# A change to a kernel

A Trainium2 kernel in raw Bass. Each change is traced through the code before it is run; then its result is given, and at the end why.

## The inputs

From the reference program:

~~~python
kernel_name = 'mk_recurrent_d2_jaxref_r8_5a5467'
~~~

The reference program's inputs, by name, type and shape:

~~~text
L0_attn_x: float32 [4, 256, 256]
L0_attn_wq: float32 [256, 256]
L0_attn_bq: float32 [256]
L0_attn_wk: float32 [256, 64]
L0_attn_bk: float32 [64]
L0_attn_wv: float32 [256, 64]
L0_attn_bv: float32 [64]
L0_attn_wo: float32 [256, 256]
L0_attn_bo: float32 [256]
L0_ffn_W_up: float32 [1024, 256]
L0_ffn_b_up: float32 [1024]
L0_ffn_W_down: float32 [128, 1024]
L0_ffn_b_down: float32 [128]
L0_ffn_W_q: float32 [1024, 128]
L0_ffn_keys: float32 [8, 45, 2, 64]
L0_ffn_down_embed: float32 [2048, 128]
L0_ffn_up_embed: float32 [2048, 256]
L1_attn_Wq: float32 [256, 256]
L1_attn_Wkv: float32 [256, 128]
L1_attn_Wo: float32 [256, 256]
L1_attn_bo: float32 [256]
L1_ffn_weight: int8 [256, 256]
L1_ffn_w_scale: float32 [256, 1]
L1_ffn_bias: float32 [256]
~~~

## The kernel

This version passes the check below. Parts that the changes do not touch are left out, as marked.

~~~python
import concourse.bass as bass
from concourse import mybir
from concourse.alu_op_type import AluOpType as ALU
from contextlib import ExitStack
F32 = mybir.dt.float32
BF16 = mybir.dt.bfloat16
F16 = mybir.dt.float16
I32 = mybir.dt.int32
U32 = mybir.dt.uint32
I8 = mybir.dt.int8
ACT = mybir.ActivationFunctionType
AX = mybir.AxisListType
P = 128
B, S, D = 4, 256, 256
# ... lines 15 to 26 left out
CLEARED_FROM = 64
# ... lines 28 to 55 left out
PE_PLAN = """
# ... lines 57 to 68 left out
    max0:1.28 max0:1.29 max0:1.30 max0:1.31 keep:2.0 norm1:0.0 add:0.23 qkv1:0.0 turnq:0.0 nm0:1.0 add:0.24 sim:2.0 sc0:1.0
    sc0:1.1 sc0:1.2 quant:0.0 sim:2.1 sc0:1.3 add:0.25 pv0:1.0 pv0:1.1 sc0:1.4 sc0:1.5 sc0:1.6 max1:0.0 sc0:1.7 max1:0.1 pv0:1.2
    sc0:1.8 pv0:1.3 sc0:1.9 sc0:1.10 max1:0.2 sc0:1.11 max1:0.3 pv0:1.4 sc0:1.12 pv0:1.5 sc0:1.13 sc0:1.14 max1:0.4 sc0:1.15
    pv0:1.6 sc0:1.16 add:0.26 pv0:1.7 sc0:1.17 sc0:1.18 sc0:1.19 max1:0.5 add:0.27 pv0:1.8 pv0:1.9 sc0:1.20 sc0:1.21 sc0:1.22
    max1:0.6 max1:0.7 sc0:1.23 max1:0.8 pv0:1.10 sc0:1.24 pv0:1.11 sc0:1.25 sc0:1.26 sc0:1.27 max1:0.9 max1:0.10 pv0:1.12
    pv0:1.13 add:0.28 sc0:1.28 sc0:1.29 sc0:1.30 max1:0.11 sc0:1.31 pv0:1.14 pv0:1.15 qkv0:2.0 add:0.29 nm1:0.0 ctx0:1.0 sc1:0.0
# ... lines 75 to 79 left out
    max0:2.31 keep:3.0 norm1:1.0 sim:3.0 add:0.40 nm0:2.0 qkv1:1.0 sc0:2.0 sc0:2.1 sc0:2.2 add:0.41 ctx1:0.0 sc0:2.3 pv0:2.0
# ... lines 81 to 83 left out
    sc0:2.28 max1:1.0 sc0:2.29 max1:1.1 pv0:2.13 sc0:2.30 pv0:2.14 sc0:2.31 max1:1.2 max1:1.3 add:0.45 pv0:2.15 max1:1.4
    qkv0:3.0 max1:1.5 ctx0:2.0 add:0.46 flip0:2.0 add:0.47 proj0:2.0 max1:1.6 max1:1.7 max0:3.0 max0:3.1 add:0.48 add:0.49
    max0:3.2 max0:3.3 max0:3.4 max0:3.5 max0:3.6 max0:3.7 add:0.50 max0:3.8 max0:3.9 max0:3.10 max0:3.11 max0:3.12 max0:3.13
    max0:3.14 add:0.51 max0:3.15 max1:1.8 max1:1.9 max0:3.16 max1:1.10 max1:1.11 max0:3.17 add:0.52 max0:3.18 max0:3.19
# ... lines 88 to 90 left out
    sc0:3.3 pv0:3.0 sc0:3.4 sc0:3.5 norm1:2.0 pv0:3.1 sc0:3.6 sc0:3.7 pv0:3.2 sc0:3.8 qkv1:2.0 add:0.56 pv0:3.3 sc0:3.9 sc0:3.10
    sc0:3.11 flip1:1.0 pv0:3.4 sc0:3.12 pv0:3.5 sc0:3.13 sc0:3.14 proj1:1.0 add:0.57 pv0:3.6 sc0:3.15 sc0:3.16 sc0:3.17 pv0:3.7
    sc0:3.18 add:0.58 sc0:3.19 pv0:3.8 sc0:3.20 sc0:3.21 max1:2.0 pv0:3.9 sc0:3.22 sc0:3.23 max1:2.1 pv0:3.10 sc0:3.24 sc0:3.25
    max1:2.2 pv0:3.11 add:0.59 pv0:3.12 sc0:3.26 sc0:3.27 sc0:3.28 max1:2.3 max1:2.4 sc0:3.29 max1:2.5 pv0:3.13 sc0:3.30
    pv0:3.14 sc0:3.31 max1:2.6 add:0.60 pv0:3.15 max1:2.7 max1:2.8 max1:2.9 max1:2.10 max1:2.11 turnq:2.0 add:0.61 ctx0:3.0
    nm1:2.0 quant:2.0 flip0:3.0 sc1:2.0 add:0.62 proj0:3.0 sc1:2.1 sc1:2.2 sc1:2.3 pv1:2.0 sc1:2.4 add:0.63 pv1:2.1 sc1:2.5
    sc1:2.6 sc1:2.7 pv1:2.2 sc1:2.8 pv1:2.3 sc1:2.9 sc1:2.10 sc1:2.11 pv1:2.4 norm1:3.0 pv1:2.5 qkv1:3.0 ctx1:2.0 flip1:2.0
    proj1:2.0 warm:3.0 max1:3.0 max1:3.1 max1:3.2 max1:3.3 max1:3.4 max1:3.5 max1:3.6 max1:3.7 max1:3.8 max1:3.9 max1:3.10 max1:3.11
# ... lines 99 to 101 left out
ACT_PLAN = """
    init:0.0 norm0:0.0 init:0.1 up:0.0 up:0.1 up:0.2 init:0.2 up:0.3 fold:0.0 down:0.0 sim:0.0 qkv0:0.0 texp:0.2 keep:0.0
    sim:0.1 texp:0.3 tanh:0.0 diag:0.0 tanh:0.1 texp:0.1 diag:0.1 tanh:0.2 diag:0.2 tanh:0.3 diag:0.3 tanh:0.4 diag:0.4
    norm0:1.0 tanh:0.5 diag:0.5 up:1.0 up:1.1 up:1.2 tanh:0.6 up:1.3 diag:0.6 tanh:0.7 diag:0.7 down:1.0 gate:0.0 tanh:0.8
    diag:0.8 tanh:0.9 diag:0.9 keep:1.0 tanh:0.10 nm0:0.0 sim:1.0 diag:0.10 sim:1.1 sc0:0.0 sc0:0.1 sc0:0.2 sc0:0.3 tanh:0.11
    sc0:0.4 sc0:0.5 sc0:0.6 diag:0.11 texp:1.0 sc0:0.7 sc0:0.8 sc0:0.9 sc0:0.10 sc0:0.11 tanh:0.12 sc0:0.12 sc0:0.13 sc0:0.14
    diag:0.12 sc0:0.15 tanh:0.13 sc0:0.16 sc0:0.17 diag:0.13 ev0:0.0 sc0:0.18 sc0:0.19 sc0:0.20 sc0:0.21 sc0:0.22 sc0:0.23
    texp:1.1 sc0:0.24 tanh:0.14 sc0:0.25 sc0:0.26 sc0:0.27 sc0:0.28 sc0:0.29 diag:0.14 sc0:0.30 sc0:0.31 tanh:0.15 diag:0.15
    ev0:0.1 qkv0:1.0 norm0:2.0 tanh:0.16 up:2.0 diag:0.16 up:2.1 flip0:0.0 tanh:0.17 up:2.2 diag:0.17 up:2.3 proj0:0.0 tanh:0.18
    gate:0.1 down:2.0 diag:0.18 tanh:0.19 diag:0.19 tanh:0.20 diag:0.20 tanh:0.21 diag:0.21 tanh:0.22 diag:0.22 tanh:0.23
    diag:0.23 keep:2.0 norm1:0.0 tanh:0.24 qkv1:0.0 diag:0.24 gate:1.0 turnq:0.0 nm0:1.0 tanh:0.25 sim:2.0 sc0:1.0 diag:0.25
    sc0:1.1 sc0:1.2 quant:0.0 sc0:1.3 sim:2.1 sc0:1.4 sc0:1.5 sc0:1.6 out1:0.0 sc0:1.7 sc0:1.8 tanh:0.26 sc0:1.9 sc0:1.10
    sc0:1.11 sc0:1.12 sc0:1.13 diag:0.26 sc0:1.14 sc0:1.15 tanh:0.27 texp:2.0 sc0:1.16 diag:0.27 ev0:1.0 sc0:1.17 sc0:1.18
    sc0:1.19 sc0:1.20 sc0:1.21 sc0:1.22 sc0:1.23 sc0:1.24 tanh:0.28 sc0:1.25 sc0:1.26 sc0:1.27 diag:0.28 sc0:1.28 tanh:0.29
    sc0:1.29 sc0:1.30 sc0:1.31 diag:0.29 ev0:1.1 qkv0:2.0 nm1:0.0 tanh:0.30 texp:2.1 sc1:0.0 sc1:0.1 sc1:0.2 diag:0.30 sc1:0.3
    tanh:0.31 flip0:1.0 sc1:0.4 diag:0.31 proj0:1.0 ev1:0.0 sc1:0.5 sc1:0.6 sc1:0.7 sc1:0.8 tanh:0.32 gate:1.1 diag:0.32 sc1:0.9
    sc1:0.10 sc1:0.11 tanh:0.33 ev1:0.1 diag:0.33 norm0:3.0 tanh:0.34 diag:0.34 up:3.0 up:3.1 tanh:0.35 up:3.2 diag:0.35 up:3.3
    tanh:0.36 diag:0.36 down:3.0 tanh:0.37 diag:0.37 tanh:0.38 diag:0.38 tanh:0.39 diag:0.39 gate:2.0 tanh:0.40 keep:3.0
    diag:0.40 norm1:1.0 sim:3.0 nm0:2.0 tanh:0.41 diag:0.41 qkv1:1.0 sc0:2.0 sc0:2.1 sc0:2.2 sc0:2.3 sc0:2.4 sc0:2.5 sc0:2.6
    sc0:2.7 texp:3.0 sc0:2.8 tanh:0.42 sc0:2.9 sc0:2.10 sc0:2.11 sc0:2.12 sc0:2.13 diag:0.42 sc0:2.14 sc0:2.15 tanh:0.43
    sc0:2.16 diag:0.43 sc0:2.17 sc0:2.18 sc0:2.19 ev0:2.0 sim:3.1 sc0:2.20 sc0:2.21 sc0:2.22 flip1:0.0 tanh:0.44 sc0:2.23
    sc0:2.24 sc0:2.25 diag:0.44 sc0:2.26 sc0:2.27 sc0:2.28 tanh:0.45 sc0:2.29 sc0:2.30 diag:0.45 sc0:2.31 ev0:2.1 tanh:0.46
    qkv0:3.0 texp:3.1 diag:0.46 tanh:0.47 diag:0.47 flip0:2.0 tanh:0.48 proj0:2.0 diag:0.48 tanh:0.49 gate:2.1 diag:0.49
    tanh:0.50 diag:0.50 tanh:0.51 diag:0.51 tanh:0.52 diag:0.52 nm1:1.0 tanh:0.53 diag:0.53 sc1:1.0 sc1:1.1 tanh:0.54 sc1:1.2
    sc1:1.3 diag:0.54 ev1:1.0 sc1:1.4 sc1:1.5 turnq:1.0 sc1:1.6 sc1:1.7 tanh:0.55 quant:1.0 sc1:1.8 diag:0.55 nm0:3.0 sc1:1.9
    sc1:1.10 sc1:1.11 out1:1.0 ev1:1.1 sc0:3.0 sc0:3.1 sc0:3.2 sc0:3.3 sc0:3.4 tanh:0.56 sc0:3.5 gate:3.0 norm1:2.0 sc0:3.6
    diag:0.56 sc0:3.7 sc0:3.8 qkv1:2.0 tanh:0.57 sc0:3.9 sc0:3.10 sc0:3.11 flip1:1.0 sc0:3.12 diag:0.57 sc0:3.13 sc0:3.14
    tanh:0.58 sc0:3.15 diag:0.58 sc0:3.16 sc0:3.17 ev0:3.0 sc0:3.18 sc0:3.19 sc0:3.20 sc0:3.21 tanh:0.59 sc0:3.22 sc0:3.23
    diag:0.59 sc0:3.24 sc0:3.25 sc0:3.26 sc0:3.27 sc0:3.28 tanh:0.60 sc0:3.29 diag:0.60 sc0:3.30 sc0:3.31 ev0:3.1 tanh:0.61
    diag:0.61 turnq:2.0 nm1:2.0 tanh:0.62 diag:0.62 quant:2.0 flip0:3.0 sc1:2.0 out1:2.0 tanh:0.63 proj0:3.0 sc1:2.1 diag:0.63
    sc1:2.2 sc1:2.3 sc1:2.4 ev1:2.0 gate:3.1 sc1:2.5 sc1:2.6 sc1:2.7 sc1:2.8 sc1:2.9 sc1:2.10 sc1:2.11 norm1:3.0 ev1:2.1
    qkv1:3.0 flip1:2.0 turnq:3.0 quant:3.0 nm1:3.0 out1:3.0 sc1:3.0 sc1:3.1 sc1:3.2 sc1:3.3 sc1:3.4 sc1:3.5 ev1:3.0 sc1:3.6
    sc1:3.7 sc1:3.8 sc1:3.9 sc1:3.10 sc1:3.11 ev1:3.1 flip1:3.0
"""
DVE_PLAN = """
    norm0:0.0 hs:0.0 hs:0.1 hs:0.2 hs:0.3 topv:0.2 topi:0.2 topp:0.2 topl:0.2 topv:0.3 topw:0.2 topi:0.3 topp:0.3 topl:0.3
    dots:0.0 split0:0.0 zs:0.0 topw:0.3 topv:0.1 acc:0.0 topi:0.1 dots:0.1 topp:0.1 zs:0.1 topl:0.1 acc:0.1 dots:0.2 max0:0.0
    max0:0.1 max0:0.2 zs:0.2 dots:0.3 acc:0.2 zs:0.3 max0:0.3 acc:0.3 max0:0.4 max0:0.5 max0:0.6 topw:0.1 dots:0.4 norm0:1.0
    zs:0.4 max0:0.7 acc:0.4 max0:0.8 dots:0.5 max0:0.9 zs:0.5 acc:0.5 hs:1.0 dots:0.6 hs:1.1 max0:0.10 hs:1.2 zs:0.6 max0:0.11
    hs:1.3 acc:0.6 max0:0.12 max0:0.13 dots:0.7 max0:0.14 zs:0.7 acc:0.7 max0:0.15 max0:0.16 mix:0.0 max0:0.17 max0:0.18
    dots:0.8 max0:0.19 max0:0.20 max0:0.21 zs:0.8 max0:0.22 acc:0.8 max0:0.23 max0:0.24 max0:0.25 dots:0.9 max0:0.26 max0:0.27
    max0:0.28 zs:0.9 max0:0.29 acc:0.9 max0:0.30 max0:0.31 nm0:0.0 dots:0.10 zs:0.10 acc:0.10 topv:1.0 topi:1.0 dots:0.11
    topp:1.0 zs:0.11 topl:1.0 acc:0.11 dots:0.12 topw:1.0 topv:1.1 zs:0.12 dots:0.13 acc:0.12 zs:0.13 topi:1.1 acc:0.13 topp:1.1
    dots:0.14 topl:1.1 zs:0.14 dots:0.15 acc:0.14 zs:0.15 topw:1.1 acc:0.15 norm0:2.0 dots:0.16 split0:1.0 over0:0.0 over0:0.1
    zs:0.16 acc:0.16 dots:0.17 hs:2.0 hs:2.1 zs:0.17 acc:0.17 hs:2.2 hs:2.3 res0:0.0 dots:0.18 mix:0.1 zs:0.18 acc:0.18 max0:1.0
    res0:0.1 max0:1.1 max0:1.2 dots:0.19 max0:1.3 max0:1.4 max0:1.5 zs:0.19 norm1:0.0 acc:0.19 dots:0.20 max0:1.6 max0:1.7
    max0:1.8 zs:0.20 max0:1.9 acc:0.20 max0:1.10 max0:1.11 max0:1.12 dots:0.21 max0:1.13 max0:1.14 max0:1.15 zs:0.21 max0:1.16
    acc:0.21 max0:1.17 max0:1.18 max0:1.19 dots:0.22 max0:1.20 max0:1.21 max0:1.22 zs:0.22 max0:1.23 acc:0.22 max0:1.24
    max0:1.25 max0:1.26 dots:0.23 max0:1.27 max0:1.28 max0:1.29 zs:0.23 max0:1.30 acc:0.23 max0:1.31 round1:0.0 dots:0.24
    mix:1.0 nm0:1.0 zs:0.24 acc:0.24 split1:0.0 dots:0.25 zs:0.25 acc:0.25 topv:2.0 out1:0.0 topi:2.0 dots:0.26 max1:0.0
    max1:0.1 topp:2.0 zs:0.26 dots:0.27 acc:0.26 zs:0.27 max1:0.2 acc:0.27 max1:0.3 max1:0.4 max1:0.5 topl:2.0 dots:0.28
    max1:0.6 max1:0.7 max1:0.8 zs:0.28 topw:2.0 acc:0.28 dots:0.29 max1:0.9 max1:0.10 topv:2.1 zs:0.29 max1:0.11 acc:0.29
    nm1:0.0 topi:2.1 dots:0.30 topp:2.1 split0:2.0 over0:1.0 over0:1.1 zs:0.30 dots:0.31 acc:0.30 zs:0.31 topl:2.1 acc:0.31
    res0:1.0 dots:0.32 mix:1.1 topw:2.1 zs:0.32 max0:2.0 acc:0.32 dots:0.33 norm0:3.0 zs:0.33 max0:2.1 acc:0.33 dots:0.34
    max0:2.2 res0:1.1 zs:0.34 max0:2.3 acc:0.34 norm1:1.0 dots:0.35 hs:3.0 hs:3.1 max0:2.4 zs:0.35 acc:0.35 hs:3.2 max0:2.5
    hs:3.3 dots:0.36 max0:2.6 zs:0.36 acc:0.36 dots:0.37 max0:2.7 max0:2.8 max0:2.9 zs:0.37 max0:2.10 acc:0.37 max0:2.11
    max0:2.12 max0:2.13 max0:2.14 dots:0.38 max0:2.15 max0:2.16 max0:2.17 zs:0.38 max0:2.18 acc:0.38 max0:2.19 max0:2.20
    max0:2.21 dots:0.39 max0:2.22 max0:2.23 max0:2.24 zs:0.39 max0:2.25 acc:0.39 max0:2.26 max0:2.27 max0:2.28 mix:2.0 dots:0.40
    max0:2.29 max0:2.30 max0:2.31 zs:0.40 nm0:2.0 acc:0.40 dots:0.41 topv:3.0 zs:0.41 topi:3.0 acc:0.41 topp:3.0 dots:0.42
    topl:3.0 zs:0.42 dots:0.43 acc:0.42 zs:0.43 over1:0.0 acc:0.43 over1:0.1 split1:1.0 dots:0.44 topw:3.0 topv:3.1 zs:0.44
    topi:3.1 acc:0.44 dots:0.45 fin1:0.0 zs:0.45 max1:1.0 acc:0.45 max1:1.1 max1:1.2 max1:1.3 round1:1.0 dots:0.46 max1:1.4
    topp:3.1 split0:3.0 over0:2.0 over0:2.1 zs:0.46 dots:0.47 acc:0.46 zs:0.47 max1:1.5 acc:0.47 dots:0.48 topl:3.1 zs:0.48
    max1:1.6 res0:2.0 acc:0.48 dots:0.49 max0:3.0 max0:3.1 mix:2.1 zs:0.49 max1:1.7 acc:0.49 res0:2.1 topw:3.1 dots:0.50
    max0:3.2 max0:3.3 zs:0.50 max0:3.4 acc:0.50 max0:3.5 max0:3.6 max0:3.7 dots:0.51 max0:3.8 max0:3.9 max0:3.10 zs:0.51
    max0:3.11 acc:0.51 max0:3.12 max0:3.13 max0:3.14 dots:0.52 max0:3.15 max1:1.8 max1:1.9 zs:0.52 max0:3.16 acc:0.52 max1:1.10
    max1:1.11 max0:3.17 nm1:1.0 max0:3.18 dots:0.53 max0:3.19 max0:3.20 zs:0.53 acc:0.53 max0:3.21 max0:3.22 max0:3.23 dots:0.54
    max0:3.24 max0:3.25 max0:3.26 zs:0.54 max0:3.27 acc:0.54 max0:3.28 max0:3.29 max0:3.30 max0:3.31 dots:0.55 nm0:3.0 zs:0.55
    acc:0.55 out1:1.0 norm1:2.0 dots:0.56 mix:3.0 over1:1.0 over1:1.1 zs:0.56 acc:0.56 dots:0.57 split1:2.0 zs:0.57 acc:0.57
# ... lines 170 to 176 stand in the diff
    x:0.0 weights:0.0 weights:0.1 weights:0.2 weights:0.3 ones:0.0 res:0.0 x:1.0 store0:0.0 stack0:0.0 x:2.0 x:3.0 store0:1.0
    stack0:1.0 res:1.0 store1:0.0 stack1:0.0 store0:2.0 stack0:2.0 res:2.0 store1:1.0 stack1:1.0 out:0.0 store0:3.0 stack0:3.0
    res:3.0 store1:2.0 stack1:2.0 out:1.0 store1:3.0 stack1:3.0 out:2.0 out:3.0
"""
PER_BATCH = {"norm0": 1, "up": CB // 2, "down": 1, "fold": 2, "sim": 2 * TT, "keep": 1, "qkv0": 2, "max0": H0, "nm0": 1,
             "ctx0": TT, "flip0": 1, "proj0": 1, "norm1": 1, "qkv1": 2, "turnq": 1, "quant": 1, "max1": UNITS[1], "nm1": 1,
             "ctx1": TT, "flip1": 1, "proj1": 1}
PER_CALL = dict({k: 1 for k in PER_BATCH}, fold=2, sim=2, qkv0=2, qkv1=2, ctx0=TT, ctx1=TT)
def pair_of(n):
    return n // 4, n % 4 // 2, n % 2
def quad_of(n):
    if n < QUADS[1]:
        return n, 0, 0
    k = n - QUADS[1]
    return 2 * (k // 4) + k % 2, 1, k % 4 // 2
def block_of(layer, a):
    n, first = (sum(1 for p, _ in PAIRS[layer] if p in of) for of in ((a,), range(a)))
    return slice(WIDTH[layer] * first, WIDTH[layer] * (first + n)), n
def read(plan):
    calls = []
    for word in plan.split():
        stage, at = word.split(":")
        b, n = at.split(".")
        calls.append((stage, int(b), int(n)))
    return calls
def before(calls, users):
    last, found = None, {}
    for call in calls:
        if call[0] in users:
            found[call], last = last, call
    return found
class Turns:
    def __init__(self, calls):
        self.bank, self.earlier, order = {}, {}, []
        for stage, b, n in calls:
            for k in range(PER_CALL.get(stage, 0)):
                use = stage, PER_BATCH[stage] * b + PER_CALL[stage] * n + k
                self.bank[use] = len(order) % TURNS
                self.earlier[use] = order[-TURNS] if len(order) >= TURNS else None
                order.append(use)
class Chain:
    def __init__(self, eng, sem):
        self.eng, self.sem, self.n = eng, sem, 0
    def mark(self, ins):
        self.n += 1
        ins.then_inc(self.sem, 1)
    def settle(self, but=0):
        self.eng.wait_ge(self.sem, self.n - but)
    def link(self, ins):
        self.mark(ins)
        self.settle()
def top_count(b, t):
    return 1 + max(n for n, (bb, k) in enumerate(TOPS) if bb == b and HEAD_SETS[k][0] == t)
def wait_from(eng, sem, value):
    if value > 0:
        eng.wait_ge(sem, value)
def build(nc, x, consts, w, tab, out):
    ctx = ExitStack()
    with ctx:
        def sb(name, shape, dt=F32):
            return ctx.enter_context(nc.sbuf_tensor(name, shape, dt))
        def pb(name, shape, dt=F32):
            return ctx.enter_context(nc.psum_tensor(name, shape, dt))
        def sem(name):
            return ctx.enter_context(nc.semaphore(name))
        def full(t):
            return t[tuple(slice(None) for _ in t.shape)]
        PE, ACTE, DVE, SP = read(PE_PLAN), read(ACT_PLAN), read(DVE_PLAN), read(SP_PLAN)
# ... lines 245 to 289 left out
        h2 = sb("h2", [P, 2, TT, PRIV])
        sims = sb("sims", [P, TT, 2, 2 * NH * NK])
        top = sb("top", [P, 2, FH, TOP])
        topi = sb("topi", [P, 2, FH, TOP], U32)
        topf = sb("topf", [P, 2, FH, TOP])
        best = sb("best", [P, FH, TOP])
        bestp = sb("bestp", [P, FH, TOP], U32)
        bestij = sb("bestij", [P, 2, FH, TOP], U32)
        bestf = sb("bestf", [P, 2, FH, TOP])
        hot = sb("hot", [P, 2 * FH, TOP, TOP])
        flat = hot[:, :, :, :].rearrange("p a b c -> p (a b c)")
        sums = flat[:, 0:FH * TOP * TOP].rearrange("p (h n) -> p h n", n=TOP * TOP)
        rest = flat[:, 0:(DC + 1) * S].rearrange("p (c t) -> p c t", t=S)
        zjunk = flat.rearrange("p (k n) -> p k n", n=PRIV)
        picked = sb("picked", [P, 2, FH * TOP])
        sdiff = sb("sdiff", [P, FH, TOP])
        sexp = sb("sexp", [P, FH, TOP])
        ssum = sb("ssum", [P, FH])
        wts = sb("wts", [P, 2, TT, FH, TOP])
        idx = sb("idx", [P, 2, TT, FH * TOP], I32)
        rows = sb("rows", [P, RING, TOP, ROW])
        wqf = rows[:, 0, :, :].rearrange("p k n -> p (k n)")[:, 0:2 * NH * PRIV].rearrange("p (c n) -> p c n", n=PRIV)
        keys = rows[:, 1, 0, :][:, 0:2 * NH * NK].rearrange("p (c k) -> p c k", k=NK)
        z = sb("z", [P, FACTORS, TOP])
        za = sb("za", [P, FACTORS, TOP])
        zt = sb("zt", [P, FACTORS, TOP])
        zs = sb("zs", [P, FACTORS, TOP])
        diag = sb("diag", [P, 2, ON_PE, P])
        acc = sb("acc", [P, 2, TT, D])
        mixed = sb("mixed", [P, D])
        gate0 = sb("gate0", [P, D])
        qk = sb("qk", [P, DC + 1, S])
        parts = sb("parts", [P, PARTS, DC + 1, S], BF16)
        stackq = [sb("stackq0", [P, H0, S], BF16), sb("stackq1", [P, H1, S], BF16)]
        stackk = [sb("stackk0", [P, KV0, S], BF16), sb("stackk1", [P, KV1, S], BF16)]
        scratchq = [nc.dram_tensor(f"scratchq{n}", (PARTS, P, DC, S), BF16, kind="Internal").ap() for n in range(2)]
        scratchk = [nc.dram_tensor(f"scratchk{n}", (PARTS, VD, S), BF16, kind="Internal").ap() for n in range(2)]
        v0 = sb("v0", [P, TT, (KV0 + 1) * WIN])
        v1 = sb("v1", [P, TT, KV1 * WIN])
        v0at = v0[:, :, 0:KV0 * WIN].rearrange("p t (g r) -> p t g r", r=WIN)[:, :, :, LEAD:LEAD + HD0]
        v0one = v0[:, :, 0:KV0 * WIN].rearrange("p t (g r) -> p t g r", r=WIN)[:, :, :, LEAD + HD0:LEAD + HD0 + 1]
        v1at = v1[:, :, :].rearrange("p t (g r) -> p t g r", r=WIN)[:, :, :, 0:HD1]
        v1one = v1[:, :, :].rearrange("p t (g r) -> p t g r", r=WIN)[:, :, :, HD1:HD1 + 1]
        nmax = [sb("nmax0", [P, TT, H0]), sb("nmax1", [P, TT, H1])]
        nmaxd = sb("nmaxd", [P, H1])
        nrest = picked[:, :, 0:H0]
        nparts = [sb("nparts0", [P, TT, PARTS, H0], BF16), sb("nparts1", [P, TT, PARTS, H1], BF16)]
        nmaxT = [sb("nmaxT0", [PARTS * H0, S], BF16), sb("nmaxT1", [PARTS * H1, S], BF16)]
        probs = sb("probs", [P, PROBS, TT * S])
        hs = sb("hs", [P, CB, S])
        rinv = sb("rinv", [P, TT, H0])
        ctxT = sb("ctxT", [P, OUT_BLOCKS, S])
        heads = sb("heads", [P, TT, D])
        headsT = sb("headsT", [P, DC, S])
        proj = sb("proj", [P, TT, D])
        gate1 = sb("gate1", [P, TT, D])
        xres = sb("xres", [P, TT, D])
        x1 = sb("x1", [P, 2, TT, D])
        qf = sb("qf", [P, TT, D])
        xn1, x1T = qf, headsT
        amax = sb("amax", [P, TT])
        qscale = sb("qscale", [P, TT])
        qb = sb("qb", [P, TT, D], BF16)
        qbT = sb("qbT", [P, DC, S], BF16)
        o16 = full(qb).bitcast(F16)
        turn = [pb(f"turn{n}", [P, 512]) for n in range(TURNS)]
        scores = pb("scores", [P, SCORES, 512])
        outs = pb("outs", [P, OUT_BLOCKS // 2 * S])
# ... lines 358 to 364 stand in the diff
        drained["ctx0"], drained["ctx1"] = heads_ready
        xn0_ready, hs_ready = sem("xn0_ready"), sem("hs_ready")
        sdiff_ready, sexp_ready, topk_done, wts_ready = sem("sdiff_ready"), sem("sexp_ready"), sem("topk_done"), sem("wts_ready")
        split_ready = [sem("split0_ready"), sem("split1_ready")]
        stored, stack_in = [sem("stored0"), sem("stored1")], [sem("stack0_in"), sem("stack1_in")]
        gathered = [sem(f"gathered{n}") for n in range(RING)]
        za_ready, zt_ready, zs_ready = sem("za_ready"), sem("zt_ready"), sem("zs_ready")
        diag_ready, up_done, acc_done, mixed_ready = sem("diag_ready"), sem("up_done"), sem("acc_done"), sem("mixed_ready")
        scores_ready = [sem("scores0_ready"), sem("scores1_ready")]
        nparts_ready = [sem("nparts0_ready"), sem("nparts1_ready")]
        nmax_in = [sem("nmax0_in"), sem("nmax1_in")]
        exp_done = [sem("exp0_done"), sem("exp1_done")]
        pv_done = [sem("pv0_done"), sem("pv1_done")]
        ctx_in = [sem("ctx0_in"), sem("ctx1_in")]
        gate_ready, x1_ready = sem("gate_ready"), sem("x1_ready")
        xn1_ready, qb_ready = sem("xn1_ready"), sem("qb_ready")
        o16_ready, gate1_ready, y_ready = sem("o16_ready"), sem("gate1_ready"), sem("y_ready")
        chain = sem("chain")
        loads = [(ups_in, [(ident, consts["ident"]), (wup, w["wup"]), (bup, w["bup"])]),
                 (sims_in, [(wdown, w["wdown"]), (bdown, w["bdown"]), (wqf, w["wqf"]), (keys, w["keys"]),
                            (iota8, consts["iota8"])]),
                 (att_in, [(wq0, w["wq0"]), (bq0, w["bq0"]), (wk0, w["wk0"]), (bk0, w["bk0"]),
                           (wv0, w["wv0"]), (bv0, w["bv0"])]),
                 (late_in, [(wo0, w["wo0"]), (bo0, w["bo0"]), (wq1, w["wq1"]), (wk1, w["wk1"]), (wv1, w["wv1"]),
                            (wo1, w["wo1"]), (bo1, w["bo1"]), (w8, w["w8"]), (wsc, w["wsc"]), (qbias, w["qbias"]),
                            (slopeq, consts["slopeq"]), (slopek, consts["slopek"]), (maskb, consts["maskb"]), (maskT, consts["maskT"])])]
        UPS_IN, SIMS_IN, ATT_IN, LATE_IN = (16 * len(tiles) for _, tiles in loads)
        STACK_IN = [16 * 2 * PARTS for _ in PAIRS]
        STORED = 32
        def tokens(t, b):
            return t[bass.ds(b, 1), :, :].rearrange("a (t p) d -> p (a t) d", p=P)
        block = ctx.enter_context(nc.Block())
        @block.sync
        def _(sp):
            def load_x(b, _):
                if b >= 1:
                    sp.wait_ge(xn0_ready, b)
                sp.dma_start(full(xnext), tokens(x, b)).then_inc(x_in, 16)
            def load_weights(_, n):
                arrived, tiles = loads[n]
                for tile, src in tiles:
                    dst = tile if isinstance(tile, bass.AP) else full(tile)
# ... lines 407 to 413 stand in the diff
                sp.dma_start(full(xres), tokens(x, b)).then_inc(xres_in, 16)
            def store_parts(layer, b):
                sp.wait_ge(split_ready[layer], b + 1)
                sp.dma_start(scratchq[layer].rearrange("a p c t -> p a c t"), parts[:, :, 0:DC, :]).then_inc(stored[layer], 16)
                sp.dma_start(scratchk[layer].rearrange("a p t -> p a t"), parts[0:VD, :, DC, :]).then_inc(stored[layer], 16)
            def load_stack(layer, b):
# ... lines 420 to 426 stand in the diff
                    src = scratchq[layer][a].rearrange("(d h) c t -> d (h c t)", d=hd)
                    dst = stackq[layer][r, :, :].rearrange("r h t -> r (h t)")
                    sp.dma_start(dst, src.unsqueeze(1).broadcast_to([hd, n, src.shape[1]]))\
                        .then_inc(stack_in[layer], 16)
                    src = scratchk[layer][0:n].rearrange("c (d g) t -> d c (g t)", d=hd)
                    sp.dma_start(stackk[layer][r, :, :].rearrange("r g t -> r (g t)"), src)\
                        .then_inc(stack_in[layer], 16)
            def store0(b, _):
                store_parts(0, b)
            def store1(b, _):
                store_parts(1, b)
            def stack0(b, _):
                load_stack(0, b)
            def stack1(b, _):
                load_stack(1, b)
            def store_out(b, _):
                sp.wait_ge(y_ready, b + 1)
                sp.dma_start(tokens(out, b), full(gate1)).then_inc(out_done, 16)
            stages = {"x": load_x, "weights": load_weights, "ones": load_ones, "res": load_res, "store0": store0,
                      "store1": store1, "stack0": stack0, "stack1": stack1, "out": store_out}
            for stage, b, n in SP:
                stages[stage](b, n)
# ... lines 449 to 462 stand in the diff
                for n, (bb, k) in enumerate(TOPS):
                    if bb == b and HEAD_SETS[k][:2] == (t, h):
                        pool.wait_ge(topk_done, n + 1)
                if g >= RING:
                    pool.wait_ge(up_done, g - RING + 1)
                    pool.wait_ge(acc_done, g - RING + 1)
                for c in range(TOP):
                    nc.gpsimd.indirect_dma_start(
                        rows[:, slot, c, :], None, tab,
                        bass.IndirectOffsetOnAxis(ap=idx[:, b % 2, t, TOP * h + c:TOP * h + c + 1], axis=0),
                    ).then_inc(gathered[slot], 16)
        @block.tensor
        def _(pe):
            mm = nc.tensor.matmul
            tr = nc.tensor.transpose
            handed = before(PE, ("pv0", "pv1"))
            def bank(stage, n):
                earlier = turns.earlier[stage, n]
                if earlier:
                    pe.wait_ge(drained[earlier[0]], earlier[1] + 1)
                return turn[turns.bank[stage, n]]
            def flip_tiles(ps, src, eye):
                for t in range(TT):
                    for c in range(DC):
                        ins = tr(ps[:, c * S + t * P:c * S + (t + 1) * P], src[:, t, c * P:(c + 1) * P], eye)
                return ins
            def norm0(b, _):
                if b == 0:
                    pe.wait_ge(ups_in, UPS_IN)
                pe.wait_ge(xn0_ready, b + 1)
                flip_tiles(bank("norm0", b), xn, full(ident)).then_inc(filled["norm0"], 1)
            def up(b, j):
                if j == 0:
                    pe.wait_ge(drained["norm0"], b + 1)
                ps = bank("up", CB // 2 * b + j)
                for a in range(2):
                    for c in range(DC):
                        ins = mm(ps[:, a * S:(a + 1) * S], wup[:, c, (2 * j + a) * P:(2 * j + a + 1) * P], xnT[:, c, :],
                                 start=(c == 0), stop=(c == DC - 1))
                ins.then_inc(filled["up"], 1)
            def down(b, _):
                if b == 0:
                    pe.wait_ge(sims_in, SIMS_IN)
                ps = bank("down", b)
                for cb in range(CB):
                    if cb % 2 == 0:
                        pe.wait_ge(hs_ready, CB // 2 * b + cb // 2 + 1)
                    ins = mm(ps[:, 0:S], wdown[:, cb, :], hs[:, cb, :], start=(cb == 0), stop=(cb == CB - 1))
                ins.then_inc(filled["down"], 1)
            def fold(_, n):
                pe.wait_ge(sims_in, SIMS_IN)
                banks = [bank("fold", 0), bank("fold", 1)]
                for c in range(2 * NH):
                    for par in range(2):
                        r = slice(KD * par, KD * par + KD)
                        ins = mm(banks[par][:, c * NK:(c + 1) * NK], wqf[r, c, :], keys[r, c, :], start=True, stop=True)
                ins.then_inc(filled["fold"], 2)
            def sim(b, t):
                if t == 0:
                    pe.wait_ge(drained["down"], b + 1)
                if b == 0 and t == 0:
                    pe.wait_ge(drained["fold"], 2)
                for par in range(2):
                    mm(bank("sim", 2 * TT * b + 2 * t + par)[:, 0:2 * NH * NK], h2T[:, t * P:(t + 1) * P], simw[:, par, :],
                       start=True, stop=True).then_inc(filled["sim"], 1)
            def keep(b, _):
                pe.wait_ge(drained["down"], b + 1)
                ps = bank("keep", b)
# ... lines 531 to 557 left out
            def norm1(b, _):
                pe.wait_ge(xn1_ready, b + 1)
                flip_tiles(bank("norm1", b), xn1, full(ident)).then_inc(filled["norm1"], 1)
            def qkv1(b, _):
                if b == 0:
                    pe.wait_ge(late_in, LATE_IN)
                pe.wait_ge(drained["norm1"], b + 1)
                qkv("qkv1", b, wq1, wk1, wv1, None, x1T)
            def turnq(b, _):
                if b == 0:
                    pe.wait_ge(halves, 2)
                pe.wait_ge(qb_ready, b + 1)
                flip_tiles(bank("turnq", b)[:, 0:S].bitcast(BF16), qb, full(identb)).then_inc(filled["turnq"], 1)
            def quant(b, _):
                if b == 0:
                    pe.wait_ge(halves, 3)
# ... lines 574 to 580 left out
            def max0(b, m):
# ... lines 582 to 584 left out
                for t in range(TT):
                    ins = mm(ps[:, t * S:(t + 1) * S], stackq[0][r, m, t * P:(t + 1) * P], stackk[0][r, m // QUAD, :],
                             start=True, stop=True)
                ins.then_inc(filled["max0"], 1)
            def max1(b, m):
                if m == 0:
                    if b == 0:
                        pe.wait_ge(late_in, LATE_IN)
                        pe.wait_ge(halves, 2)
                    pe.wait_ge(stack_in[1], STACK_IN[1] * (b + 1))
                u, tq, tk = quad_of(m)
                ps, q, k = bank("max1", UNITS[1] * b + m), slice(tq * P, (tq + 1) * P), slice(tk * P, (tk + 1) * P)
                each = ps[:, :].rearrange("p (j k) -> p j k", k=P)
                mm(each, slopek[:, 0, q], slopeq[:, QUAD * u:QUAD * (u + 1), k], start=True, stop=False)
                for j in range(QUAD):
                    ins = mm(ps[:, j * P:(j + 1) * P], stackq[1][:, QUAD * u + j, q], stackk[1][:, u, k], start=False,
# ... lines 601 to 603 left out
                ins.then_inc(filled["max1"], 1)
            def flip_maxima(layer, b):
                stage, rows_of = ("nm0", "nm1")[layer], PARTS * HEADS[layer]
                if b == 0:
                    pe.wait_ge(halves, 2)
# ... lines 609 to 623 left out
            def sc0(b, m):
                if m == 0:
                    if b == 0:
                        pe.wait_ge(ones_in, 16)
# ... lines 628 to 630 left out
                mm(scores[:, score_bank(0, UNITS[0] * b + m), :], stackk[0][:, u, kc * P:(kc + 1) * P], stackq[0][:, hd:hd + 2, :],
                   start=True, stop=True).then_inc(scores_ready[0], 1)
            def sc1(b, m):
# ... lines 634 to 639 left out
                ins = mm(to, stackk[1][:, u, k], stackq[1][:, hd, q], start=False, stop=tq != tk)
# ... lines 641 to 716 left out
            def warm(b, n):
                pe.wait_ge(mixed_ready, TT * (b + 1))
                for _ in range(WARM[n]):
                    mm(experts[:, :, :], full(identb), stackk[0][:, 0:TT, :], start=True, stop=True)
            stages = {"warm": warm, "norm0": norm0, "up": up, "down": down, "fold": fold, "sim": sim, "keep": keep, "qkv0": qkv0,
                      "max0": max0, "nm0": nm0, "sc0": sc0, "pv0": pv0, "ctx0": ctx0, "flip0": flip0, "proj0": proj0,
                      "norm1": norm1, "qkv1": qkv1, "turnq": turnq, "quant": quant, "max1": max1, "nm1": nm1, "sc1": sc1,
                      "pv1": pv1, "ctx1": ctx1, "flip1": flip1, "proj1": proj1, "add": add}
            for stage, b, n in PE:
                stages[stage](b, n)
        @block.scalar
        def _(act):
            fn = nc.scalar.activation
            handed = before(ACTE, ("norm1", "flip0", "flip1"))
            contexts = before(ACTE, ("ev0", "ev1"))
            projected = before(ACTE, ("qkv0", "qkv1"))
            def free_parts(taken, each, call):
                if call:
                    act.wait_ge(taken[int(call[0][3])], each * (call[1] + 1))
            def bank(stage, n):
                act.wait_ge(filled[stage], n + 1)
                return turn[turns.bank[stage, n]]
            def copy_out(stage, n, dst, cols=512):
                fn(dst, bank(stage, n)[:, 0:cols], ACT.Copy).then_inc(drained[stage], 1)
            def init(_, n):
                if n == 0:
                    act.wait_ge(ups_in, UPS_IN)
                    fn(bup_half[:, :], bup[:, :], ACT.Copy, scale=0.5).then_inc(halves, 1)
                elif n == 1:
                    act.wait_ge(att_in, ATT_IN)
                    fn(identb[:, :], ident[:, :], ACT.Copy)
                    fn(bq0s[:, :], bq0[:, :], ACT.Copy, scale=HD0 ** -0.5).then_inc(halves, 1)
                else:
                    act.wait_ge(late_in, LATE_IN)
                    fn(full(w8b), full(w8).bitcast(I8), ACT.Copy).then_inc(halves, 1)
            def norm0(b, _):
                wait_from(act, filled["up"], CB // 2 * b)
                wait_from(act, filled["qkv0"], 2 * b)
                copy_out("norm0", b, xnT[:, :, :])
            def up(b, j):
                if b == 0 and j == 0:
                    act.wait_ge(halves, 1)
                ps = bank("up", CB // 2 * b + j)
                wait_from(act, hs_ready, CB // 2 * b + j - 1)
                if j == 0:
                    wait_from(act, filled["down"], b)
                for a in range(2):
                    cb = 2 * j + a
                    fn(th_up[:, 2 * (j % 2) + a, :], ps[:, a * S:(a + 1) * S], ACT.Tanh, bias=bup_half[:, cb:cb + 1], scale=0.5)
                    ins = fn(hs[:, cb, :], ps[:, a * S:(a + 1) * S], ACT.Identity, bias=bup[:, cb:cb + 1])
                ins.then_inc(drained["up"], 1)
            def down(b, _):
                if b == 0:
                    act.wait_ge(sims_in, SIMS_IN)
                ps = bank("down", b)
                wait_from(act, filled["sim"], 2 * TT * b)
                wait_from(act, filled["keep"], b)
                fn(h2T[:, :], ps[:, 0:S], ACT.Identity, bias=bdown[:, 0:1], scale=0.5).then_inc(drained["down"], 1)
            def fold(_, n):
                for par in range(2):
                    copy_out("fold", par, simw[:, par, :], 2 * NH * NK)
            def sim(b, t):
                if b >= 1:
                    act.wait_ge(topk_done, top_count(b - 1, t))
                for par in range(2):
                    copy_out("sim", 2 * TT * b + 2 * t + par, sims[:, t, par, :], 2 * NH * NK)
            def keep(b, _):
                wait_from(act, za_ready, GROUPS * (b - 1))
                copy_out("keep", b, h2[:, b % 2, :, :], S)
            def texp(b, n):
                h = slice(*HEAD_SETS[n][1:])
                act.wait_ge(sdiff_ready, TOPS.index((b, n)) + 1)
                fn(sexp[:, h, :], sdiff[:, h, :], ACT.Exp).then_inc(sexp_ready, 1)
# ... lines 790 to 796 stand in the diff
                    fn(qk[:, a, :], ps[:, a * S:(a + 1) * S], ACT.Identity, bias=bq0s[:, a:a + 1], scale=HD0 ** -0.5)
                free_parts(stored, STORED, projected["qkv0", b, 0])
                for a in range(DC):
                    ins = fn(parts[:, 0, a, :], ps[:, a * S:(a + 1) * S], ACT.Identity, bias=bq0s[:, a:a + 1],
                             scale=HD0 ** -0.5)
                ins.then_inc(drained["qkv0"], 1)
                ps = bank("qkv0", 2 * b + 1)
                fn(qk[:, DC, :], ps[:, 0:S], ACT.Identity, bias=bk0[:, 0:1])
                fn(parts[:, 0, DC, :], ps[:, 0:S], ACT.Identity, bias=bk0[:, 0:1])
                wait_from(act, pv_done[0], PRODUCTS[0] * b)
                fn(v0at, ps[:, S:S + TT * VD].rearrange("p (t g d) -> p t g d", t=TT, d=HD0), ACT.Copy)\
                    .then_inc(drained["qkv0"], 1)
            def qkv1(b, _):
                ps = bank("qkv1", 2 * b)
                free_parts(split_ready, 1, projected["qkv1", b, 0])
                fn(qk[:, 0:DC, :], ps[:, :], ACT.Copy, scale=HD1 ** -0.5)
                free_parts(stored, STORED, projected["qkv1", b, 0])
                fn(parts[:, 0, 0:DC, :], ps[:, :], ACT.Copy, scale=HD1 ** -0.5).then_inc(drained["qkv1"], 1)
                ps = bank("qkv1", 2 * b + 1)
                fn(qk[:, DC, :], ps[:, 0:S], ACT.Copy)
                fn(parts[:, 0, DC, :], ps[:, 0:S], ACT.Copy)
                wait_from(act, pv_done[1], PRODUCTS[1] * b)
                fn(v1at, ps[:, S:S + TT * VD].rearrange("p (t g d) -> p t g d", t=TT, d=HD1), ACT.Copy)\
                    .then_inc(drained["qkv1"], 1)
            def free_headsT(call):
                if call:
                    stage, b, _ = call
                    reader, n = {"norm1": ("qkv1", 2 * (b + 1)), "flip0": ("proj0", b + 1), "flip1": ("proj1", b + 1)}[stage]
                    act.wait_ge(filled[reader], n)
            def norm1(b, _):
                free_headsT(handed["norm1", b, 0])
                copy_out("norm1", b, x1T[:, :, :])
            def flip0(b, _):
                free_headsT(handed["flip0", b, 0])
                copy_out("flip0", b, headsT[:, :, :])
            def flip1(b, _):
                free_headsT(handed["flip1", b, 0])
                copy_out("flip1", b, headsT[:, :, :])
            def proj0(b, _):
                wait_from(act, x1_ready, TT * b)
                copy_out("proj0", b, proj[:, :, :])
            def turnq(b, _):
                fn(qbT[:, :, :], bank("turnq", b)[:, 0:S].bitcast(BF16), ACT.Copy).then_inc(drained["turnq"], 1)
            def quant(b, _):
                copy_out("quant", b, qf[:, :, :])
            def out1(b, _):
                act.wait_ge(o16_ready, b + 1)
                wait_from(act, out_done, 16 * b)
                fn(gate1[:, :, :], o16[:, :, :], ACT.Tanh, scale=0.5).then_inc(gate1_ready, 1)
            def exponent(layer, n):
                at = nth[layer, n]
                act.wait_ge(scores_ready[layer], n + 1)
                if at >= PROBS:
                    other, k = scored[at - PROBS]
                    act.wait_ge(pv_done[other], k // AT_ONCE + 1)
                fn(probs[:, at % PROBS, :], scores[:, at % SCORES, :], ACT.Exp).then_inc(exp_done[layer], 1)
            def sc0(b, m):
                exponent(0, UNITS[0] * b + m)
            def sc1(b, m):
                exponent(1, UNITS[1] * b + m)
            def take_context(layer, b, half):
                earlier = contexts["ev0" if layer == 0 else "ev1", b, half]
                if half == 0 and earlier:
                    act.wait_ge(filled["ctx" + earlier[0][2]], TT * (earlier[1] + 1))
                act.wait_ge(pv_done[layer], PRODUCTS[layer] * b + (FIRST_HALF, PRODUCTS)[half][layer])
                fn(ctxT[:, OUT_BLOCKS // 2 * half:OUT_BLOCKS // 2 * (half + 1), :], outs[:, :], ACT.Copy).then_inc(ctx_in[layer], 1)
            def ev0(b, half):
                take_context(0, b, half)
            def ev1(b, half):
                take_context(1, b, half)
            def place_maxima(layer, b):
# ... lines 868 to 873 left out
                act.dma_start((stackq[0], slopeq)[layer][r:r + PARTS, :, :], full(nmaxT[layer])).then_inc(nmax_in[layer], 16)
# ... lines 875 to 894 left out
            stages = {"init": init, "norm0": norm0, "up": up, "down": down, "fold": fold, "sim": sim, "keep": keep, "texp": texp,
                      "qkv0": qkv0, "qkv1": qkv1, "norm1": norm1, "flip0": flip0, "flip1": flip1, "proj0": proj0,
# ... lines 897 to 901 left out
        def _(dve):
            v = nc.vector
            c = Chain(dve, chain)
            handed = before(DVE, ("over0", "over1"))
# ... lines 906 to 923 left out
            def norm0(b, _):
                dve.wait_ge(x_in, 16 * (b + 1))
                wait_from(dve, hs_ready, CB // 2 * b)
                normalise(xnext, xn).then_inc(xn0_ready, 1)
# ... lines 928 to 1011 left out
            def split1(b, _):
# ... lines 1013 to 1061 left out
            def max1(b, m):
                u, tq, tk = quad_of(m)
                dve.wait_ge(filled["max1"], UNITS[1] * b + m + 1)
                ps, hd = turn[turns.bank["max1", UNITS[1] * b + m]], slice(QUAD * u, QUAD * (u + 1))
                to = nmaxd[:, hd] if tk else nmax[1][:, tq, hd]
                v.tensor_reduce(to, ps[:, :].rearrange("p (j k) -> p j k", k=P), AX.X, ALU.max, negate=True)\
                    .then_inc(drained["max1"], 1)
            def split_maxima(layer, b):
                heads_of, to = HEADS[layer], nparts[layer]
                less = nrest[:, :, 0:heads_of]
                dve.wait_ge(drained[("max0", "max1")[layer]], UNITS[layer] * (b + 1))
# ... lines 1073 to 1083 left out
            def over(layer, b, t):
                stage, heads_of, d = ("ctx0", "ctx1")[layer], HEADS[layer], WIDTH[layer]
                earlier = handed[("over0", "over1")[layer], b, t]
# ... lines 1087 to 1100 left out
            def over1(b, t):
# ... lines 1102 to 1116 left out
            def norm1(b, _):
                dve.wait_ge(x1_ready, TT * (b + 1))
                normalise(x1[:, b % 2, :, :], xn1).then_inc(xn1_ready, 1)
            def round1(b, _):
# ... lines 1121 to 1124 left out
                dve.wait_ge(filled["norm1"], b + 1)
# ... lines 1126 to 1138 left out
            def fin1(b, _):
# ... lines 1140 to 1148 left out
            stages = {"norm0": norm0, "hs": hidden, "topv": top_values, "topi": top_index, "topp": top_pairs, "topl": top_lookup,
                      "topw": top_weights, "split0": split0, "split1": split1, "dots": dots, "zs": factors, "acc": add_up,
                      "max0": max0, "max1": max1, "nm0": nm0, "nm1": nm1, "over0": over0, "over1": over1, "mix": mix,
                      "res0": res0, "norm1": norm1, "round1": round1, "out1": out1, "fin1": fin1}
# ... lines 1153 to 1226 left out
~~~

## The check

Each version is built for the chip and then run in the instruction-level simulator with its race detector on. The run must end, and the outputs must be finite and agree with the reference within bounds. A version can fail by a data race, a semaphore race, a deadlock, NaN or inf, wrong values, a read of memory that it has not written, or a refusal by the build. The simulator fills memory that was never written with NaN and refuses most reads of bytes that still belong to an earlier tile. The race detector takes semaphore waits and drains, with what follows from them, as order. Queue order serves between TensorE's matmuls and transposes, except in the row-tile case below; on another engine it does not order a compute instruction's write after an earlier compute instruction's read, whatever the distance. It also counts as data races, when nothing orders them, two engines on one PSUM bank and 32-partition quadrant, reads included; two matmuls from different row tiles of one tiling mode into one bank and quadrant; and two Pool instructions in which different Q7 cores both read or both write the same 16 partitions, the cores being counted from each operand's start partition. A wait on an engine's compute instruction covers its earlier compute instructions. Most reads of SBUF or PSUM bytes last written under another tensor's name are refused, padding included.

## Change 1, to the kernel above

~~~diff
--- before.py
+++ after.py
@@ -170,7 +170,7 @@
     dots:0.58 fin1:1.0 zs:0.58 round1:2.0 acc:0.58 dots:0.59 max1:2.0 zs:0.59 acc:0.59 max1:2.1 max1:2.2 dots:0.60 max1:2.3
     max1:2.4 zs:0.60 max1:2.5 acc:0.60 max1:2.6 dots:0.61 max1:2.7 max1:2.8 max1:2.9 zs:0.61 acc:0.61 max1:2.10 max1:2.11
     nm1:2.0 dots:0.62 over0:3.0 over0:3.1 zs:0.62 acc:0.62 out1:2.0 dots:0.63 zs:0.63 acc:0.63 res0:3.0 mix:3.1 res0:3.1
-    norm1:3.0 split1:3.0 over1:2.0 over1:2.1 fin1:2.0 max1:3.0 max1:3.1 round1:3.0 max1:3.2 max1:3.3 max1:3.4 max1:3.5 max1:3.6
+    norm1:3.0 split1:3.0 over1:2.0 over1:2.1 fin1:2.0 round1:3.0 max1:3.0 max1:3.1 max1:3.2 max1:3.3 max1:3.4 max1:3.5 max1:3.6
     max1:3.7 max1:3.8 max1:3.9 max1:3.10 max1:3.11 nm1:3.0 out1:3.0 over1:3.0 over1:3.1 fin1:3.0
 """
 SP_PLAN = """
@@ -358,7 +358,7 @@
         experts = pb("experts", [P, TT, D])
         ups_in, sims_in, att_in, late_in = sem("ups_in"), sem("sims_in"), sem("att_in"), sem("late_in")
         x_in, xres_in, out_done, cleared = sem("x_in"), sem("xres_in"), sem("out_done"), sem("cleared")
-        halves, ones_in = sem("halves"), sem("ones_in")
+        halves, ones_in, stacks_cleared = sem("halves"), sem("ones_in"), sem("stacks_cleared")
         filled = {k: sem(f"filled_{k}") for k in PER_BATCH}
         heads_ready = [sem("heads0_ready"), sem("heads1_ready")]
         drained = {k: sem(f"drained_{k}") for k in PER_BATCH if k not in ("ctx0", "ctx1")}
@@ -407,7 +407,7 @@
                     sp.dma_start(dst, src).then_inc(arrived, 16)
             def load_ones(_, n):
                 r = MAX_AT[0]
-                sp.wait_ge(cleared, 1)
+                sp.wait_ge(stacks_cleared, 1)
                 sp.dma_start(stackk[0][r:r + PARTS, :, :], consts["ones"]).then_inc(ones_in, 16)
             def load_res(b, _):
                 wait_from(sp, x1_ready, TT * b)
@@ -420,7 +420,7 @@
                 hd = WIDTH[layer]
                 sp.wait_ge(stored[layer], STORED * (b + 1))
                 if layer == 0 and b == 0:
-                    sp.wait_ge(cleared, 1)
+                    sp.wait_ge(stacks_cleared, 1)
                 wait_from(sp, scores_ready[layer], UNITS[layer] * b)
                 for a in range(PARTS):
                     r, n = block_of(layer, a)
@@ -449,14 +449,15 @@
             sp.wait_ge(out_done, 16 * B)
         @block.gpsimd
         def _(pool):
-            nc.gpsimd.memset(stackk[0][CLEARED_FROM:P, :, :], 0.0)
-            nc.gpsimd.memset(stackq[0][CLEARED_FROM:P, :, :], 0.0).then_inc(cleared, 1)
-            pool.wait_ge(cleared, 1)
             nc.gpsimd.memset(full(v0), 0.0)
             nc.gpsimd.memset(full(v1), 0.0).then_inc(cleared, 1)
-            pool.wait_ge(cleared, 2)
+            pool.wait_ge(cleared, 1)
             nc.gpsimd.memset(v0one, 1.0)
             nc.gpsimd.memset(v1one, 1.0).then_inc(cleared, 1)
+            pool.wait_ge(cleared, 2)
+            pool.wait_ge(xn0_ready, 1)
+            nc.gpsimd.memset(stackk[0][CLEARED_FROM:P, :, :], 0.0)
+            nc.gpsimd.memset(stackq[0][CLEARED_FROM:P, :, :], 0.0).then_inc(stacks_cleared, 1)
             for g in range(B * GROUPS):
                 b, s = g // GROUPS, g % GROUPS
                 t, h, slot = s // FH, s % FH, g % RING
@@ -790,7 +791,7 @@
             def qkv0(b, _):
                 if b == 0:
                     act.wait_ge(halves, 2)
-                    act.wait_ge(cleared, 3)
+                    act.wait_ge(cleared, 2)
                 ps = bank("qkv0", 2 * b)
                 free_parts(split_ready, 1, projected["qkv0", b, 0])
                 for a in range(DC):
~~~

### Trace

1. The hunks in order:
   - DVE_PLAN: `round1:3.0` moves ahead of `max1:3.0 max1:3.1`. It touches `qf`, `qb`, `nmax[1]`, `nmaxd`, the turn banks, `filled["norm1"]` and `drained["max1"]`.
   - Semaphores: `stacks_cleared` is new.
   - `load_ones`: the wait moves from `cleared >= 1` to `stacks_cleared >= 1`. The destination is `stackk[0][r:r + PARTS]`.
   - `load_stack`, layer 0 and b 0: the same exchange, for `stackq[0]` and `stackk[0]`.
   - gpsimd: the `v0`/`v1` memsets come first and the stack memsets come last, after `cleared >= 2` and `xn0_ready >= 1`.
   - ACT `qkv0`: `cleared` 3 becomes 2.

2. Counts of `cleared`. Pool's increments are now the `v1` zero memset (to 1) and the `v1one` memset (to 2). The second is issued after `pool.wait_ge(cleared, 1)`, so the two cannot change places. ACT's `act.wait_ge(cleared, 2)` therefore means that both zeroing and ones are done. The printed waits on `cleared` are these three only. Any further wait in an omitted line is not visible, and nothing is concluded from one.

3. Counts of `stacks_cleared`. There is one increment, on the `stackq[0]` memset, and both SP waits ask for 1. No second increment can meet them. The `stackk[0]` memset carries no increment, but it precedes on the same engine, and by the check a wait on an engine's compute instruction covers its earlier compute instructions. SP's DMA into `stackk[0]` is thus ordered after it too.

4. Is there a cycle through `pool.wait_ge(xn0_ready, 1)`? `xn0_ready` is incremented by DVE `norm0`, first in DVE_PLAN, which needs `x_in >= 16`; `wait_from(dve, hs_ready, 0)` emits nothing. SP_PLAN begins `x:0.0 weights:0.0 ... weights:0.3 ones:0.0`, and `load_x` at b 0 waits for nothing. So x arrives, DVE reaches 1, Pool clears the stacks, and SP passes `ones:0.0`. The weights were issued before that wait. SP's next calls, `res:0.0` (no wait at b 0) and `x:1.0` (`xn0_ready >= 1`), ask nothing new. `xn0_ready` has one printed incrementer, DVE, so the added waiter makes no ambiguity. No cycle.

5. Do Pool's cores clash? `v0`, `v1`, `v0one` and `v1one` start at partition 0, so core 4 writes 64 to 79. `stackk[0][64:128]` starts at 64 with cores counted from there, so core 0 writes 64 to 79. Different cores would write the same 16 partitions, and the Trainium skill's GPSIMD engine reference says consecutive Pool instructions are not a barrier between the cores. Between the groups stands `pool.wait_ge(cleared, 2)`, met only by the completion of `v1one`, which covers `v0one`. Inside each group the start partition is the same. The 0-to-1 refill of `v0one` and `v1one` over the zeroed bytes is held by `pool.wait_ge(cleared, 1)`. These pairs are ordered.

6. What follows the stack memsets on Pool? Formerly the last memsets before the gathers began at partition 0; now they begin at 64, with no Pool wait on `stacks_cleared`. The first gather waits for `topk_done`, which does not follow from the stacks. Is there a pair of writes? `indirect_dma_start` reads `idx` and the table, and its destination `rows` is written by the DMA engines, as the Trainium skill's DMA page describes for descriptors generated on Pool. The memsets read no tensor, so no "both read" pair exists, and the gather's data write is not a core's write. `rows` and the stacks are separate tensors. The descriptor rings are a separate carveout, and nothing printed treats them as a tensor of the kernel. No conflict is shown.

7. Could another engine touch the stacks early? `place_maxima` writes `stackq[0]` from an ACT DMA. It follows `nm0`, which follows DVE's `drained["max0"]`, which follows PE's `max0`. `max0` reads `stackq[0]`; its stack wait at lines 582 to 584 is left out. `max1` prints the analogous `pe.wait_ge(stack_in[1], ...)`. The change touches no line of `max0`, and its input comes from Pool's stack memsets and from SP's loads, which now wait for `stacks_cleared`. `sc0` b 0 waits `ones_in >= 16`, given by SP after the same wait. `warm` reads `stackk[0][:, 0:TT, :]` after `mixed_ready`; the visible call is `warm:3.0`, after all `sc0` calls. Calls of `warm` in omitted plan lines are not visible.

8. Is the dropped cover on ACT missed? ACT formerly learned of the stack clearing through `cleared` 3. `qkv0` itself writes `qk`, `parts` and `v0at`, so only `v0` matters here, and 2 covers it. `v1at` is written in `qkv1:0.0`, later in ACT_PLAN than `qkv0:0.0`, and ACT has by then passed `cleared >= 2`, which covers `v1`. PE's reads of the ones columns in `v0` and `v1` come through ACT's `drained["qkv0"]` and `drained["qkv1"]`.

9. The DVE move. New sequence: `over1:2.1 fin1:2.0 round1:3.0 max1:3.0 ... max1:3.11 nm1:3.0`. `round1:3.0` has the printed `dve.wait_ge(filled["norm1"], b + 1)`, that is 4. PE's plan places `norm1:3.0` before `qkv1:3.0 ctx1:2.0 flip1:2.0 proj1:2.0 warm:3.0 max1:3.0`, so the wait asks for nothing behind `max1:3.0`. PE may stall at a later `max1` bank until `drained["max1"]` moves, but DVE reaches it after `round1`, so no cycle closes through the printed wait. Lines 1121 to 1124 and 1126 to 1138 are left out.

10. Memory of the move. `qf` doubles as `xn1`; the wait on `filled["norm1"]` 4 shows PE has finished reading it. `qb` doubles as `o16`, read by ACT `out1:2.0`. DVE's `out1:2.0` and `fin1:2.0` remain ahead of `round1:3.0` as before. `max1` reads a turn bank and writes `nmaxd` and `nmax[1]`, none of which are `qf` or `qb`. Its increments of `drained["max1"]` keep their order among themselves, and `split_maxima` at `nm1:3.0` still follows with `UNITS[1] * 4`. Queue distance was never an order here, so losing two instructions between `fin1` and `round1` removes none. `max1` makes no `Chain` mark, so the chain numbers are unchanged.

11. Legality. The memsets on Pool keep their SBUF operands, and one extra semaphore name is added among about a hundred. No memory grows.

12. Weighing. No certain fault appears. The riskiest new access is the `stackk[0][64:128]` memset on cores counted from partition 64 after full-height memsets, closed by `pool.wait_ge(cleared, 2)`. The SP loads that overwrite those rows are closed by `sp.wait_ge(stacks_cleared, 1)`. What remains uncertain is the unprinted body of `round1` and how the gathers beside the last memsets are counted. The forecast is a pass.

Verdict before the run: it passes the check (chance of passing: 85 in 100).

### Result

The version passed the check. It also gave the right result on a Trainium2 chip.

## Why change 1 passed

A near version failed with a data race:

~~~text
RaceCondition: Serialization hazard (Pool instruction with Q7 core 4 writing SBUF partitions 64-79 then Pool instruction with Q7 core 0 writing SBUF partitions 64-79): the earlier instruction is Pool instruction #8 and engine Pool is only synchronized with Pool instructions through #6 when the current instruction issues; two Q7 cores both reading, or both writing, the same 16 SBUF partitions at the same time can corrupt data and hang the Pool engine (seen on trn2 hardware). Make the Pool engine wait for the earlier instruction's completion before it issues the current one.
Earlier instruction:
[cut]
~~~

From that version to this one:

~~~diff
--- before.py
+++ after.py
@@ -455,4 +455,5 @@
             nc.gpsimd.memset(v0one, 1.0)
             nc.gpsimd.memset(v1one, 1.0).then_inc(cleared, 1)
+            pool.wait_ge(cleared, 2)
             pool.wait_ge(xn0_ready, 1)
             nc.gpsimd.memset(stackk[0][CLEARED_FROM:P, :, :], 0.0)
~~~

The place most open to a break is the Pool preamble. The memsets of `v0`, `v1`, `v0one` and `v1one` start at partition 0, so Q7 core 4 writes partitions 64-79. The stack memsets start at `CLEARED_FROM = 64`, so there core 0 writes 64-79. Two cores would then write the same 16 partitions, and the GPSIMD page of the Trainium skill says consecutive Pool instructions are no barrier between cores.

The line that keeps it right is `pool.wait_ge(cleared, 2)`, the second Pool wait on `cleared`, placed after `nc.gpsimd.memset(v1one, 1.0).then_inc(cleared, 1)`. `cleared` reaches 2 only when that memset completes, which covers `v0one` as well.

The near version differs by that one line. Its message names core 4, then core 0, on partitions 64-79, with Pool instruction #8 outstanding and Pool synchronized only through #6. That fits `pool.wait_ge(cleared, 1)` covering the two zero memsets and neither ones memset; #8 is then `v1one`, and the later instruction, with core 0 on 64-79, a stack memset. `pool.wait_ge(xn0_ready, 1)` was present there and did not help: DVE's increment says nothing of Pool's memsets.

The deciding rule comes from the message and the stated check: Pool must wait for the earlier instruction's completion.

The trace in hindsight. The forecast was right. Step 5 decided it: cores counted from the start partition, with `pool.wait_ge(cleared, 2)` between the groups; the near version's message confirms it.

Recounted: `cleared` reaches 2, `stacks_cleared` has one increment, `filled["norm1"]` is awaited at 4.

Step 6 argued without a printed rule for gathers that no clash follows the last memsets; the simulator run reported none. Step 7 rested on the left-out stack wait of `max0` and on unseen `warm` calls, steps 9 and 10 on the left-out body of `round1`; the pass shows no fault there in the simulator, and the chip gave the right result.

To carry over. When Pool memsets are reordered, count the Q7 cores from each operand's start partition; where the start changes over shared partitions, check that Pool waits on the completion of its own last earlier memset, since a wait on another engine's semaphore need not cover it.
